# A change to a kernel

A Trainium2 kernel in raw Bass. Each change is traced through the code before it is run; then its result is given, and at the end why.

## The inputs

The reference program's inputs, by name, type and shape:

~~~text
x: float32 [8, 512, 512]
ctx_1024: float32 [8, 77, 512]
L0_ffn_w1: float32 [2048, 512]
L0_ffn_b1: float32 [2048]
L0_ffn_w2: float32 [512, 2048]
L0_ffn_b2: float32 [512]
~~~

## The kernel

This version passes the check below.

~~~python
import concourse.bass as bass
from concourse import mybir
from concourse.alu_op_type import AluOpType as ALU
from contextlib import ExitStack
ACT = mybir.ActivationFunctionType
AX = mybir.AxisListType.X
F32 = mybir.dt.float32
BF16 = mybir.dt.bfloat16
P = 128
B, S, D = 8, 512, 512
T = 77
FF = 2048
Q = S // P
K = D // P
NF = FF // P
NT = B * Q
BIG = 1.0e30
EPS_LN = 1.0e-5
EPS_Q = 1.0e-8
MAGIC = 12582912.0
TWO23 = 8388608.0
C = P // B
CW = S // C + 1
SK = T + C - 1
RW = CW + 1
LAST = S - 1 - (C - 1) * CW
PAD = C * CW
DIAG = 40.0
OUT = 128.0
def constants(np):
    p = np.arange(P)
    c = RW - np.arange(RW, dtype=np.float32)
    step = np.eye(P) + np.where((p[:, None] // C == p[None, :] // C) & (p[:, None] == p[None, :] + 1), 1 / OUT, 0)
    first = np.where(p % C == 0, 0, BIG)
    begin = np.where(p % C == C - 1, RW - 1 - LAST, 0)
    return {
        "identity": np.eye(P, dtype=np.float32),
        "walk_step": step.astype(np.float32),
        "codes": np.broadcast_to(np.concatenate([c, c + DIAG]), (P, 2 * RW)).astype(np.float32).copy(),
        "ends": np.stack([first, begin], 1).astype(np.float32),
    }
WB = 8
RECIP_BITS = float(0x7EF311C3)
I32 = mybir.dt.int32
def build(nc, x, ctx_in, w1, b1, w2, b2, identity, walk_step, codes_in, ends_in, out):
    with ExitStack() as stack:
        def sb(name, shape, dt=F32):
            return stack.enter_context(nc.sbuf_tensor(name, shape, dt))
        def sem(name):
            return stack.enter_context(nc.semaphore(name))
        big = sb("big", [P, 4 * NF * S])
        xq_store = sb("xq_store", [P, NF * S])
        w1q_store = sb("w1q_store", [P, 2 * Q * S])
        w2q_store = sb("w2q_store", [P, 2 * Q * S])
        ctx_rows = sb("ctx_rows", [P, B, D])
        ybuf = sb("ybuf", [P, 4, 512])
        ident = sb("ident", [P, P])
        identb = sb("identb", [P, P], BF16)
        walk = sb("walk", [P, P], BF16)
        codes = sb("codes", [P, 2 * RW])
        ends = sb("ends", [P, 2])
        stats = sb("stats", [P, 2, Q, 6])
        mv = sb("mv", [P, 2, Q, 2])
        small = sb("small", [P, 2, 7, Q])
        aa = sb("aa", [P, B])
        tiny = sb("tiny", [P, 1])
        magic = sb("magic", [P, 1])
        walked = sb("walked", [P, SK], BF16)
        wcodes = sb("wcodes", [P, 4, SK], BF16)
        span = sb("span", [P, 2, P])
        rmax = sb("rmax", [P, 2, Q])
        part = sb("part", [P, 8])
        ymax = sb("ymax", [P, NT + 4])
        wsc = sb("wsc", [P, 3, 20])
        bcol = sb("bcol", [P, NF + K])
        aff = sb("aff", [P, 6, NF])
        qrow = sb("qrow", [1, 8])
        qsc = sb("qsc", [P, 2, 2])
        onesr = sb("onesr", [1, P])
        hmax = sb("hmax", [P, B * 4 + 3])
        x2_dram = nc.dram_tensor("x2_dram", (B, P, Q, D), F32, kind="Internal").ap()
        h_dram = nc.dram_tensor("h_dram", (4, P, NF * S), F32, kind="Internal").ap()
        cost_dram = nc.dram_tensor("cost_dram", (B, C * (SK + 1) * CW), F32, kind="Internal").ap()
        s2_dram = nc.dram_tensor("s2_dram", (K, P), F32, kind="Internal").ap()
        b2_dram = nc.dram_tensor("b2_dram", (K, P), F32, kind="Internal").ap()
        half = 2 * NF * S
        X = big[:, 0:half].rearrange("p (b q d) -> p b q d", b=B, q=Q)
        Y2T = big[:, half:2 * half].rearrange("p (b k s) -> p b k s", b=B, k=K)
        H = big[:, :].rearrange("p (n f s) -> p n f s", n=4, f=NF)
        o = half
        R = big[:, o:o + (SK + 2) * RW]
        o += (SK + 2) * RW
        M = big[:, o:o + SK * RW]
        o += SK * RW
        COST = big[:, o:o + SK * CW]
        o += SK * CW
        L = big[:, o:o + SK * RW]
        o += SK * RW
        F = big[:, o:o + SK * RW]
        o += SK * RW
        assert o <= 2 * half
        ctxT = F[:, 0:K * B * T].rearrange("p (k n) -> p k n", k=K)
        dist = [z[:, 0:4 * PAD].rearrange("p (n s) -> p n s", n=4) for z in (R, M)]
        bbw = R[:, 4 * PAD:4 * PAD + 2 * Q * T].rearrange("p (n q i) -> p n q i", n=2, q=Q)
        tail = big[:, 2 * half - 2048:2 * half]
        spans = [tail[0:T, 264 * n:264 * n + 264].bitcast(BF16) for n in range(2)]
        path = [tail[0:T, 528 + 264 * n:792 + 264 * n].bitcast(BF16) for n in range(2)]
        HI, MID, LO = [xq_store[0:T, 2048 * n:2048 * n + 2048].bitcast(BF16).rearrange("p (b d) -> p b d", b=B)
                       for n in range(3)]
        RAW = xq_store[:, :].rearrange("p (n s) -> p n s", n=NF)
        XQ = xq_store[:, :].bitcast(BF16).rearrange("p (b k s) -> p b k s", b=B, k=K)
        HQ = xq_store[:, :].bitcast(BF16).rearrange("p (n f s) -> p n f s", n=2, f=NF)
        Y = w1q_store[:, :].rearrange("p (n q d) -> p n q d", n=2, q=Q)
        YT = w2q_store[:, :].rearrange("p (n k s) -> p n k s", n=2, k=K)
        W1 = w1q_store[:, :].bitcast(BF16).rearrange("p (k f) -> p k f", k=K)
        W2 = w2q_store[:, :].bitcast(BF16).rearrange("p (f d) -> p f d", f=NF)
        XB = w1q_store[:, :].rearrange("p (n q d) -> p n q d", n=2, q=Q)
        s2row = ctx_rows[:, 0, :]
        b2row = ctx_rows[:, 1, :]
        wqb = ybuf[:, :, :].rearrange("p n s -> p (n s)").bitcast(BF16).rearrange("p (n s) -> p n s", n=8)
        bank = [stack.enter_context(nc.psum_tensor(f"bank{n}", [P, 512], F32)) for n in range(8)]
        s_dve = sem("s_dve")
        s_way = sem("s_way")
        s_w2m = sem("s_w2m")
        s_small = sem("s_small")
        s_stat = sem("s_stat")
        s_aa = sem("s_aa")
        s_sq = sem("s_sq")
        s_e = sem("s_e")
        s_const = sem("s_const")
        s_ctx = sem("s_ctx")
        s_x = [sem(f"s_xin{b}") for b in range(B)]
        s_raw = [sem(f"s_raw{n}") for n in range(3)]
        s_zero = sem("s_zero")
        s_gz = sem("s_gz")
        s_gw = [sem(f"s_gw{n}") for n in range(2)]
        s_cost = sem("s_cost")
        s_tiny = sem("s_tiny")
        s_wmax = sem("s_wmax")
        s_ctp = sem("s_ctp")
        s_ctc = sem("s_ctc")
        s_var = sem("s_var")
        s_sd = sem("s_sd")
        s_y = sem("s_y")
        s_ytp = sem("s_ytp")
        s_ytc = sem("s_ytc")
        s_bb = sem("s_bb")
        s_d = sem("s_d")
        s_d2 = sem("s_d2")
        s_s0 = sem("s_s0")
        s_rc = sem("s_rc")
        s_c = sem("s_c")
        s_v = sem("s_v")
        s_wt = sem("s_wt")
        s_wq = sem("s_wq")
        s_wtp = sem("s_wtp")
        s_wtc = sem("s_wtc")
        s_dp = sem("s_dp")
        s_look = sem("s_look")
        s_step = sem("s_step")
        s_dsk = sem("s_dsk")
        s_dskp = sem("s_dskp")
        s_ab = sem("s_ab")
        s_path = sem("s_path")
        s_ex = sem("s_ex")
        s_hi = sem("s_hi")
        s_r1 = sem("s_r1")
        s_mid = sem("s_mid")
        s_lo = sem("s_lo")
        s_x2 = sem("s_x2")
        s_nb = sem("s_nb")
        s_y2 = sem("s_y2")
        s_y2p = sem("s_y2p")
        s_y2c = sem("s_y2c")
        s_spill = sem("s_spill")
        s_mx = sem("s_mx")
        s_mxp = sem("s_mxp")
        s_qr = sem("s_qr")
        s_qb = sem("s_qb")
        s_qs = sem("s_qs")
        s_xt = sem("s_xt")
        s_xg = sem("s_xg")
        s_xq = sem("s_xq")
        s_aff = sem("s_aff")
        s_l1 = sem("s_l1")
        s_h = sem("s_h")
        s_hm = sem("s_hm")
        s_hsp = [sem(f"s_hsp{n}") for n in range(4)]
        s_hre = [sem(f"s_hre{n}") for n in range(4)]
        s_ht = sem("s_ht")
        s_hq = sem("s_hq")
        s_xb = [sem(f"s_xb{n}") for n in range(2)]
        s_xbb = sem("s_xbb")
        s_l2 = sem("s_l2")
        s_o = sem("s_o")
        s_sum = sem("s_sum")
        s_out = [sem(f"s_out{n}") for n in range(2)]
        s_s2w = sem("s_s2w")
        s_s2r = sem("s_s2r")
        s_b1 = sem("s_b1")
        s_rows = sem("s_rows")
        s_b2w = sem("s_b2w")
        s_b2r = sem("s_b2r")
        block = stack.enter_context(nc.Block())
        x_v = x.rearrange("b (q p) d -> b p q d", p=P)
        out_v = out.rearrange("b (q p) d -> b p q d", p=P)
        w1_v = w1.rearrange("(n p) d -> p n d", p=P)
        w2_v = w2.rearrange("(n p) (h f) -> p n h f", p=P, h=4)
        order = [4, 5, 6, 7, 0, 1, 2, 3]
        @block.sync
        def _(sp):
            sp.dma_start(X[:, 0, :, :], x_v[0]).then_inc(s_x[0], 16)
            for dst, src in ((ident[:, :], identity), (ybuf[:, 0, 0:P], walk_step), (codes[:, :], codes_in),
                             (ends[:, :], ends_in)):
                sp.dma_start(dst, src).then_inc(s_const, 16)
            sp.dma_start(ctx_rows[0:T, :, :], ctx_in.rearrange("b i d -> i b d")).then_inc(s_ctx, 16)
            for b in range(1, 3):
                sp.dma_start(X[:, b, :, :], x_v[b]).then_inc(s_x[b], 16)
            for n in range(2):
                sp.dma_start(RAW[:, 8 * n:8 * n + 8, :], w1_v[:, 8 * n:8 * n + 8, :]).then_inc(s_raw[n], 16)
                sp.dma_start(X[:, 3 + n, :, :], x_v[3 + n]).then_inc(s_x[3 + n], 16)
            for b in range(5, B):
                sp.dma_start(X[:, b, :, :], x_v[b]).then_inc(s_x[b], 16)
            with nc.allow_non_contiguous_dma(reason="2048 words, off the critical path"):
                sp.dma_start(bcol[:, 0:NF], b1.rearrange("(n p) -> p n", p=P)).then_inc(s_b1, 16)
                sp.dma_start(bcol[:, NF:NF + K], b2.rearrange("(n p) -> p n", p=P)).then_inc(s_b1, 16)
            sp.wait_ge(s_zero, 1)
            for b in range(B):
                sp.dma_start(cost_dram[b, 0:C * SK * CW].rearrange("(c t) -> c t", c=C),
                             COST[C * b:C * b + C, :]).then_inc(s_gz, 16)
            sp.dma_start(cost_dram[:, C * SK * CW:].rearrange("b (o n) -> (b o) n", o=1),
                         COST[0:B, 0:C * CW]).then_inc(s_gz, 16)
            sp.wait_ge(s_gz, 16 * (B + 1))
            def read_costs(b):
                sp.wait_ge(s_gw[b % 2], 16 * (b // 2 + 1))
                sp.dma_start(COST[C * b:C * b + C, :],
                             cost_dram[b, 0:C * SK * CW].rearrange("(c t) -> c t", c=C)).then_inc(s_cost, 16)
            for b in range(B):
                sp.wait_ge(s_c, b + 1)
                skewed = cost_dram[b].rearrange("(c z) -> c z", c=C)[:, 0:T * CW]
                sp.dma_start(skewed.rearrange("c (i j) -> i c j", j=CW),
                             dist[b % 2][0:T, 3, :].rearrange("i (c j) -> i c j", j=CW)).then_inc(s_gw[b % 2], 16)
                if b >= 1:
                    read_costs(b - 1)
            read_costs(B - 1)
            sp.wait_ge(s_wq, NF)
            sp.dma_start(RAW.rearrange("p (n h) s -> p n h s", n=4), w2_v).then_inc(s_raw[2], 16)
            for b in range(B):
                sp.wait_ge(s_x2, (b + 1) * Q)
                sp.dma_start(x2_dram[b], X[:, b, :, :]).then_inc(s_spill, 16)
            sp.wait_ge(s_s2w, 16)
            sp.wait_ge(s_lo, B)
            sp.dma_start(s2row, s2_dram.rearrange("n (o p) -> o (n p)", o=1).broadcast_to([P, D])).then_inc(s_s2r, 16)
            for n in range(4):
                for g in range(4):
                    sp.wait_ge(s_h, n * NF + 4 * g + 4)
                    sp.dma_start(h_dram[n, :, g * 2048:g * 2048 + 2048],
                                 H[:, n, 4 * g:4 * g + 4, :]).then_inc(s_hsp[n], 16)
            for i in range(B):
                if i == 0:
                    sp.wait_ge(s_spill, 16 * B)
                    sp.wait_ge(s_l1, B * NF)
                if i >= 2:
                    sp.wait_ge(s_out[i % 2], 16 * (i // 2))
                sp.dma_start(XB[:, i % 2, :, :], x2_dram[order[i]]).then_inc(s_xb[i % 2], 16)
                if i == 0:
                    sp.wait_ge(s_rows, 1)
                    with nc.allow_non_contiguous_dma(reason="512 words"):
                        sp.dma_start(b2_dram.rearrange("n p -> p n"), aff[:, 1, 0:K]).then_inc(s_b2w, 16)
                    sp.wait_ge(s_b2w, 16)
                    sp.dma_start(b2row, b2_dram.rearrange("n (o p) -> o (n p)", o=1)
                                 .broadcast_to([P, D])).then_inc(s_b2r, 16)
                if i < 4:
                    for g in range(4):
                        sp.wait_ge(s_hq, 4 * i + g + 4)
                        if g == 0:
                            sp.wait_ge(s_hsp[i], 64)
                        sp.dma_start(H[:, i, 4 * g:4 * g + 4, :],
                                     h_dram[i, :, g * 2048:g * 2048 + 2048]).then_inc(s_hre[i], 16)
                if i >= 1:
                    sp.wait_ge(s_sum, Q * i)
                    sp.dma_start(out_v[order[i - 1]], XB[:, (i - 1) % 2, :, :]).then_inc(s_out[(i - 1) % 2], 16)
            for q in range(Q):
                sp.wait_ge(s_sum, Q * (B - 1) + q + 1)
                sp.dma_start(out_v[order[B - 1]][:, q, :], XB[:, (B - 1) % 2, q, :]).then_inc(s_out[(B - 1) % 2], 16)
            sp.wait_ge(s_out[0], 16 * B // 2)
            sp.wait_ge(s_out[1], 16 * (B // 2 - 1 + Q))
        @block.gpsimd
        def _(pool):
            g = nc.gpsimd
            g.memset(COST, 0.0).then_inc(s_zero, 1)
            g.memset(tiny[:, :], 1e-30).then_inc(s_tiny, 1)
            g.memset(onesr[:, :], 1.0).then_inc(s_tiny, 1)
            g.memset(magic[:, :], MAGIC).then_inc(s_tiny, 1)
            for n in range(2):
                g.memset(dist[n][0:T, 3, S:PAD], BIG).then_inc(s_tiny, 1)
            pool.wait_ge(s_const, 64)
            g.tensor_copy(identb[:, :], ident[:, :]).then_inc(s_tiny, 1)
            g.tensor_copy(walk[:, :], ybuf[:, 0, 0:P]).then_inc(s_tiny, 1)
            pool.wait_ge(s_tiny, 7)
            for b in range(B):
                t = dist[b % 2][0:T]
                pool.wait_ge(s_sq, b + 1)
                g.tensor_tensor(t[:, 2, 0:S], t[:, 0, 0:S], t[:, 2, 0:S], ALU.subtract).then_inc(s_v, 1)
                pool.wait_ge(s_v, b + 1)
                pool.wait_ge(s_rc, b + 1)
                g.tensor_tensor(t[:, 2, 0:S], t[:, 2, 0:S], t[:, 3, 0:S], ALU.mult).then_inc(s_e, 1)
            for n in range(2 * NF):
                pool.wait_ge(s_wt, n + 1)
                if n >= 8:
                    pool.wait_ge(s_wtp, n - 7)
                g.tensor_scalar(wqb[:, n % 8, :], RAW[:, n % NF, :], -MAGIC, 1.0, ALU.add,
                                ALU.mult).then_inc(s_wq, 1)
                if n == NF + 7:
                    for b in range(B):
                        pool.wait_ge(s_hi, b + 1)
                        g.tensor_tensor(ctx_rows[0:T, b, :], ctx_rows[0:T, b, :], HI[:, b, :],
                                        ALU.subtract).then_inc(s_r1, 1)
            for b in range(B):
                pool.wait_ge(s_mid, b + 1)
                g.tensor_tensor(LO[:, b, :], ctx_rows[0:T, b, :], MID[:, b, :], ALU.subtract).then_inc(s_lo, 1)
            for b in range(B):
                pool.wait_ge(s_ab, b + 1)
                if b >= 2:
                    pool.wait_ge(s_ex, Q * (b - 1))
                g.tensor_tensor(path[b % 2], spans[0], spans[1], ALU.mult).then_inc(s_path, 1)
            pool.wait_ge(s_qs, 1)
            for b in range(1, B, 2):
                pool.wait_ge(s_y2c, (b + 1) * K)
                for k in range(K):
                    ins = g.tensor_scalar(Y2T[:, b, k, :], Y2T[:, b, k, :], qsc[:, 0, 1:2], MAGIC, ALU.mult, ALU.add)
                ins.then_inc(s_xg, 1)
            pool.wait_ge(s_b2r, 16)
            for i in range(B):
                pool.wait_ge(s_xb[i % 2], 16 * (i // 2 + 1))
                for q in range(Q):
                    g.tensor_tensor(XB[:, i % 2, q, :], XB[:, i % 2, q, :], b2row, ALU.add).then_inc(s_xbb, 1)
                for q in range(Q):
                    n = i * Q + q
                    pool.wait_ge(s_xbb, n + 1)
                    pool.wait_ge(s_o, n + 1)
                    g.tensor_tensor(XB[:, i % 2, q, :], XB[:, i % 2, q, :], ybuf[:, q, :], ALU.add).then_inc(s_sum, 1)
        @block.scalar
        def _(act):
            a = nc.scalar
            ID = ACT.Identity
            for n in range(2 * K):
                act.wait_ge(s_ctp, n + 1)
                k, h = n // 2, n % 2
                a.activation(ctxT[:, k, 4 * T * h:4 * T * h + 4 * T], bank[n % 4][:, 0:4 * T], ID).then_inc(s_ctc, 1)
            def root(n, wait):
                act.wait_ge(s_var, wait)
                a.activation(small[:, n % 2, 1, :], small[:, n % 2, 0, :], ACT.Sqrt).then_inc(s_sd, 1)
            def costs(b):
                t = dist[b % 2][0:T]
                act.wait_ge(s_d, b + 1)
                if b >= 2:
                    act.wait_ge(s_c, b - 1)
                a.activation(t[:, 0, 0:S], bank[4 + b % 2][0:T, :], ACT.Relu, bias=aa[0:T, b:b + 1],
                             scale=-2.0).then_inc(s_d2, 1)
                act.wait_ge(s_d2, b + 1)
                a.activation(t[:, 1, 0:S], t[:, 0, 0:S], ACT.Sqrt, bias=tiny[0:T, :]).then_inc(s_s0, 1)
                act.wait_ge(s_s0, b + 1)
                a.activation(t[:, 2, 0:S], t[:, 1, 0:S], ACT.Square).then_inc(s_sq, 1)
            act.wait_ge(s_tiny, 7)
            root(0, 1)
            for b in range(B):
                if b >= 2:
                    act.wait_ge(s_aa, b - 1)
                a.activation(ybuf[0:T, 1 + b % 2, :], ctx_rows[0:T, b, :], ACT.Square,
                             accum_out=aa[0:T, b:b + 1]).then_inc(s_aa, 1)
            act.wait_ge(s_aa, B)
            root(1, 2)
            for b in range(B):
                if b >= 2:
                    act.wait_ge(s_d, b - 1)
                for k in range(K):
                    act.wait_ge(s_ytp, b * K + k + 1)
                    a.activation(YT[:, b % 2, k, :], bank[k][:, :], ID).then_inc(s_ytc, 1)
                if b >= 1:
                    costs(b - 1)
                if b + 2 < B:
                    root(b, b + 3)
            costs(B - 1)
            for n in range(2 * NF + 2):
                if n < 2 * NF:
                    if n == 0:
                        act.wait_ge(s_wmax, 1)
                    if n >= NF and n % 4 == 0:
                        act.wait_ge(s_wmax, 2 + (n - NF) // 4)
                    col = n if n < NF else NF + (n - NF) // 4
                    a.activation(RAW[:, n % NF, :], RAW[:, n % NF, :], ID, bias=magic[:, :],
                                 scale=wsc[:, 2, col:col + 1]).then_inc(s_wt, 1)
                m = n - 2
                if m >= 0:
                    act.wait_ge(s_wtp, m + 1)
                    src = bank[m % 2][:, 0:256].bitcast(BF16).rearrange("p (k f) -> p k f", k=4)
                    if m < NF:
                        dst = W1[:, :, m * P:m * P + P]
                    else:
                        dt_, h = (m - NF) // 4, (m - NF) % 4
                        dst = W2[:, 4 * h:4 * h + 4, dt_ * P:dt_ * P + P]
                    a.activation(dst, src, ID).then_inc(s_wtc, 1)
                if n == NF + 4:
                    act.wait_ge(s_wq, NF + 4)
                    for b in range(B):
                        a.activation(HI[:, b, :], ctx_rows[0:T, b, :], ID).then_inc(s_hi, 1)
                if n == NF + 8:
                    act.wait_ge(s_wq, NF + 8)
                    for b in range(B):
                        act.wait_ge(s_r1, b + 1)
                        a.activation(MID[:, b, :], ctx_rows[0:T, b, :], ID).then_inc(s_mid, 1)
            with nc.allow_non_contiguous_dma(reason="512 words, off the critical path"):
                act.dma_start(s2_dram.rearrange("n p -> p n"), wsc[:, 1, NF:NF + 4]).then_inc(s_s2w, 16)
            def tokens_up(b):
                a.activation(Y2T[:, b, :, :], Y2T[:, b, :, :], ID, bias=magic[:, :],
                             scale=qsc[:, 0, 1:2]).then_inc(s_xt, 1)
            root(0, B + 1)
            for b in range(B):
                act.wait_ge(s_nb, b + 1)
                if b >= 1:
                    act.wait_ge(s_y2p, K * b)
                for q in range(Q):
                    a.activation(ybuf[:, q, :], X[:, b, q, :], ID, bias=small[:, b % 2, 6, q:q + 1],
                                 scale=small[:, b % 2, 5, q:q + 1]).then_inc(s_y2, 1)
                if b + 1 < B:
                    root(b + 1, B + b + 2)
                else:
                    act.wait_ge(s_qs, 1)
                    tokens_up(0)
                for k in range(K):
                    act.wait_ge(s_y2p, b * K + k + 1)
                    a.activation(Y2T[:, b, k, :], bank[k][:, :], ID).then_inc(s_y2c, 1)
            act.wait_ge(s_y2c, B * K)
            tokens_up(2)
            act.wait_ge(s_aff, 1)
            act.wait_ge(s_spill, 16 * B)
            for n in range(B):
                if n == 2:
                    act.wait_ge(s_xq, B)
                for f in range(NF):
                    if n >= 4 and f == 0:
                        act.wait_ge(s_hsp[n - 4], 64)
                    act.wait_ge(s_l1, n * NF + f + 1)
                    if n >= 4 and f % 4 == 0:
                        act.wait_ge(s_hm, (n - 4) * 4 + f // 4 + 1)
                    a.activation(H[:, n % 4, f, :], bank[f % 8][:, :], ACT.Relu, bias=aff[:, 1, f:f + 1],
                                 scale=aff[:, 0, f:f + 1]).then_inc(s_h, 1)
                    if n * NF + f in (7, 15):
                        tokens_up(4 + 2 * (f // 8))
            act.wait_ge(s_qs, 2)
            for i in range(B):
                for g in range(4):
                    if i >= 4:
                        act.wait_ge(s_hre[i - 4], 64)
                    for f, m in [(f, 1) for f in range(4)] if i + g == 0 else [(4 * g, 4)]:
                        a.activation(H[:, i % 4, f:f + m, :], H[:, i % 4, f:f + m, :], ID,
                                     bias=magic[:, :], scale=qsc[:, 1, 1:2]).then_inc(s_ht, 1)
        @block.vector
        def _(dve):
            v = nc.vector
            chain = [0]
            def link(ins):
                chain[0] += 1
                ins.then_inc(s_dve, 1)
                dve.wait_ge(s_dve, chain[0])
            smalls = [0]
            def small_done(ins):
                smalls[0] += 1
                ins.then_inc(s_small, 1)
            def after_small():
                dve.wait_ge(s_small, smalls[0])
            def one_bn(b, q, src, base):
                v.bn_stats(stats[:, b % 2, q, :], src).then_inc(s_stat, 1)
            def rsqrt_step(b, n):
                m = small[:, b % 2]
                after_small()
                if n == 0:
                    small_done(v.reciprocal(m[:, 2, :], m[:, 1, :]))
                elif n == 1:
                    small_done(v.tensor_tensor(m[:, 3, :], m[:, 2, :], m[:, 2, :], ALU.mult))
                elif n == 2:
                    small_done(v.tensor_tensor(m[:, 3, :], m[:, 3, :], m[:, 0, :], ALU.mult))
                elif n == 3:
                    small_done(v.tensor_scalar(m[:, 3, :], m[:, 3, :], -0.5, 1.5, ALU.mult, ALU.add))
                else:
                    small_done(v.tensor_tensor(m[:, 5, :], m[:, 2, :], m[:, 3, :], ALU.mult))
            def variance(b, n):
                dve.wait_ge(s_stat, n)
                for q in range(Q):
                    v.bn_aggr(mv[:, b % 2, q, :], stats[:, b % 2, q, :]).then_inc(s_small, 1)
                smalls[0] += Q
                after_small()
                v.tensor_scalar(small[:, b % 2, 0, :], mv[:, b % 2, :, 1], EPS_LN, None, ALU.add).then_inc(s_var, 1)
            def w1_max(n):
                if n % 8 == 0:
                    dve.wait_ge(s_raw[n // 8], 16)
                v.tensor_reduce(wsc[:, 0, n:n + 1], RAW[:, n, :], AX, ALU.max,
                                apply_absolute_value=True).then_inc(s_dve, 1)
                chain[0] += 1
            for b in range(B + 4):
                p = b - 1
                if b < B:
                    dve.wait_ge(s_x[b], 16)
                for q in range(Q):
                    if b < B:
                        v.bn_stats(stats[:, b % 2, q, :], X[:, b, q, :]).then_inc(s_stat, 1)
                    if 0 <= p < B:
                        if q == 0:
                            dve.wait_ge(s_sd, p + 1)
                        rsqrt_step(p, q)
                if 0 <= p < B:
                    rsqrt_step(p, 4)
                    m = small[:, p % 2]
                    after_small()
                    small_done(v.tensor_tensor(m[:, 4, :], m[:, 5, :], m[:, 5, :], ALU.mult))
                if b < B:
                    variance(b, Q * (b + 1))
                if 0 <= p < B:
                    if p >= 2:
                        dve.wait_ge(s_ytp, K * (p - 1))
                    for q in range(Q):
                        v.tensor_scalar(Y[:, p % 2, q, :], X[:, p, q, :], mv[:, p % 2, q, 0:1], m[:, 5, q:q + 1],
                                        ALU.subtract, ALU.mult).then_inc(s_y, 1)
                    after_small()
                    small_done(v.tensor_tensor(m[:, 4, :], m[:, 4, :], mv[:, p % 2, :, 1], ALU.mult))
                if b - 3 >= 0 and b - 3 < B:
                    n = b - 3
                    t = dist[n % 2][0:T]
                    dve.wait_ge(s_s0, n + 1)
                    if n >= 2:
                        dve.wait_ge(s_gw[n % 2], 16 * (n // 2))
                    v.tensor_scalar(t[:, 3, 0:S].bitcast(I32), t[:, 1, 0:S].bitcast(I32), -1.0, RECIP_BITS, ALU.mult,
                                    ALU.add).then_inc(s_rc, 1)
                if 3 <= b < 11:
                    w1_max(2 * (b - 3))
                if 0 <= p < B:
                    after_small()
                    if p >= 2:
                        dve.wait_ge(s_d, p - 1)
                    v.tensor_scalar(bbw[:, p % 2, :, :], m[:, 4, :].unsqueeze(2).broadcast_to([P, Q, T]), -0.5 * D,
                                    None, ALU.mult).then_inc(s_bb, 1)
                if 3 <= b < 11:
                    w1_max(2 * (b - 3) + 1)
                if b - 3 >= 0 and b - 3 < B:
                    dve.wait_ge(s_e, n + 1)
                    v.scalar_tensor_tensor(out=t[:, 3, 0:S], in0=t[:, 1, 0:S], scalar=2.0, in1=t[:, 2, 0:S],
                                           op0=ALU.mult, op1=ALU.add).then_inc(s_c, 1)
            dve.wait_ge(s_dve, chain[0])
            link(v.tensor_scalar(wsc[:, 1, 0:NF], wsc[:, 0, 0:NF], EPS_Q, 1.0 / 127.0, ALU.max, ALU.mult))
            v.reciprocal(wsc[:, 2, 0:NF], wsc[:, 1, 0:NF]).then_inc(s_wmax, 1)
            def row(t, a, n):
                return R[:, t * RW + a:t * RW + a + n]
            left = [C * (i // C) + (i % C - 1) % C for i in range(32)]
            for n in range(2):
                dve.wait_ge(s_gw[n], 16 * B // 2)
            link(v.memset(R[:, 0:2 * RW], BIG))
            link(v.tensor_copy(R[:, 0:1], ends[:, 0:1]))
            R3 = R.rearrange("p (t j) -> p t j", j=RW)
            L3 = L.rearrange("p (t j) -> p t j", j=RW)
            F3 = F.rearrange("p (t j) -> p t j", j=RW)
            v.memset(L3[:, :, 0:1], 0.0).then_inc(s_dve, 1)
            v.memset(F3[:, :, 0:1], OUT).then_inc(s_dve, 1)
            chain[0] += 2
            v.tensor_tensor(M[:, 0:CW], row(0, 1, CW), row(0, 0, CW), ALU.min).then_inc(s_dp, 1)
            dve.wait_ge(s_cost, 16 * B)
            for t in range(SK):
                dve.wait_ge(s_dp, 1 + 3 * t)
                v.tensor_tensor_scan(row(t + 1, 1, CW), M[:, t * CW:t * CW + CW], COST[:, t * CW:t * CW + CW],
                                     row(t + 1, 0, 1), ALU.min, ALU.add).then_inc(s_dp, 1)
                v.tensor_tensor(F3[:, t, 1:RW], row(t, 0, CW), row(t, 1, CW), ALU.is_le).then_inc(s_dve, 1)
                dve.wait_ge(s_dp, 2 + 3 * t)
                if t + 1 < SK:
                    v.tensor_tensor(M[:, (t + 1) * CW:(t + 2) * CW], row(t + 1, 1, CW), row(t + 1, 0, CW),
                                    ALU.min).then_inc(s_dp, 1)
                    v.stream_shuffle(row(t + 2, 0, 1), row(t + 1, CW, 1), left).then_inc(s_dp, 1)
                v.tensor_tensor(L3[:, t, 1:RW], row(t + 1, 0, CW), M[:, t * CW:t * CW + CW],
                                ALU.is_lt).then_inc(s_dve, 1)
            chain[0] += 2 * SK
            dve.wait_ge(s_dve, chain[0])
            N3 = M.rearrange("p (t j) -> p t j", j=RW)
            def way_on(k, n):
                e = SK - k * WB
                a = max(e - WB, 0)
                if e <= 0:
                    return
                if n == 0:
                    v.scalar_tensor_tensor(out=F3[:, a:e, 1:RW], in0=F3[:, a:e, 1:RW], scalar=DIAG + 1,
                                           in1=codes[:, 1:RW].unsqueeze(1).broadcast_to([P, e - a, CW]),
                                           op0=ALU.mult, op1=ALU.add).then_inc(s_way, 1)
                elif n == 1:
                    dve.wait_ge(s_way, 3 * k + 1)
                    v.scalar_tensor_tensor(out=F3[:, a:e, 1:RW], in0=L3[:, a:e, 1:RW], scalar=0.0,
                                           in1=F3[:, a:e, 1:RW], op0=ALU.is_equal, op1=ALU.mult).then_inc(s_way, 1)
                else:
                    dve.wait_ge(s_way, 3 * k + 2)
                    v.tensor_tensor_scan(M[:, a * RW:e * RW], L[:, a * RW:e * RW], F[:, a * RW:e * RW], OUT,
                                         ALU.mult, ALU.add).then_inc(s_way, 1)
            def w2_max(j):
                n, i = j // 11, j % 11
                if n >= K:
                    return
                col = wsc[:, :, NF + n:NF + n + 1]
                if j == 0:
                    dve.wait_ge(s_raw[2], 16)
                if i < 8:
                    if i == 0 and n:
                        dve.wait_ge(s_w2m, 10 * n)
                    v.tensor_reduce(part[:, i:i + 1], RAW[:, 4 * n + i // 2, 256 * (i % 2):256 * (i % 2) + 256], AX,
                                    ALU.max, apply_absolute_value=True).then_inc(s_w2m, 1)
                elif i == 8:
                    dve.wait_ge(s_w2m, 10 * n + 8)
                    v.tensor_reduce(col[:, 0, :], part[:, :], AX, ALU.max).then_inc(s_w2m, 1)
                elif i == 9:
                    dve.wait_ge(s_w2m, 10 * n + 9)
                    v.tensor_scalar(col[:, 1, :], col[:, 0, :], EPS_Q, 1.0 / 127.0, ALU.max,
                                    ALU.mult).then_inc(s_w2m, 1)
                else:
                    dve.wait_ge(s_w2m, 10 * n + 10)
                    v.reciprocal(col[:, 2, :], col[:, 1, :]).then_inc(s_wmax, 1)
            for n in range(3):
                way_on(0, n)
            both = codes[:, :].rearrange("p (n j) -> p n j", n=2)
            junk = COST[:, 0:2 * RW].rearrange("p (n j) -> p n j", n=2)
            for n in range(SK):
                t = SK - 1 - n
                if n:
                    dve.wait_ge(s_step, n)
                if n % WB == 0:
                    dve.wait_ge(s_way, 3 * (n // WB) + 3)
                at = ends[:, 1:2] if n == 0 else bank[6][:, t:t + 1]
                v.scalar_tensor_tensor(out=junk, in0=both, scalar=at,
                                       in1=N3[:, t, :].unsqueeze(1).broadcast_to([P, 2, RW]), op0=ALU.is_equal,
                                       op1=ALU.mult, accum_out=walked[:, t:t + 1]).then_inc(s_look, 1)
                if n % WB < 3:
                    way_on(n // WB + 1, n % WB)
                else:
                    w2_max((WB - 3) * (n // WB) + n % WB - 3)
            dve.wait_ge(s_look, SK)
            link(v.tensor_copy(wcodes[:, 0, SK - 1:SK], ends[:, 1:2]))
            link(v.tensor_copy(wcodes[:, 0, 0:SK - 1], bank[6][:, 0:SK - 1]))
            link(v.tensor_scalar(wcodes[:, 1, :], wcodes[:, 0, :], DIAG + 0.5, -DIAG, ALU.is_ge, ALU.mult))
            link(v.tensor_tensor(wcodes[:, 2, :], wcodes[:, 0, :], wcodes[:, 1, :], ALU.add))
            link(v.tensor_scalar(wcodes[:, 1, :], walked[:, :], DIAG + 0.5, -DIAG - 1, ALU.is_ge, ALU.mult))
            v.tensor_tensor(wcodes[:, 3, :], walked[:, :], wcodes[:, 1, :], ALU.add).then_inc(s_dsk, 1)
            dve.wait_ge(s_dskp, 1)
            link(v.tensor_copy(span[0:T, :, :], bank[7][0:T, 0:2 * P].rearrange("p (n c) -> p n c", n=2)))
            def on_path(b):
                c3 = codes[0:T, 1:RW].unsqueeze(1).broadcast_to([T, C, CW])
                sp3 = span[0:T, :, :].rearrange("p n (c b) -> p n b c", b=B)
                if b >= 1:
                    dve.wait_ge(s_path, b)
                for n, op in ((0, ALU.is_ge), (1, ALU.is_le)):
                    ins = v.tensor_tensor(spans[n].rearrange("p (c j) -> p c j", c=C), c3,
                                          sp3[:, n, b, :].unsqueeze(2).broadcast_to([T, C, CW]), op)
                ins.then_inc(s_ab, 1)
            on_path(0)
            on_path(1)
            for b in range(B + 1):
                p = b - 1
                m = small[:, p % 2]
                if b >= 2:
                    dve.wait_ge(s_y2, Q * (b - 1))
                for q in range(Q):
                    n = b * Q + q
                    if b < B:
                        dve.wait_ge(s_ex, n + 1)
                        v.tensor_tensor_reduce(X[:, b, q, :], bank[4 + n % 4][:, :], X[:, b, q, :], 1.0, -3.0e38,
                                               ALU.add, ALU.max, rmax[:, b % 2, q:q + 1]).then_inc(s_x2, 1)
                    if p >= 0:
                        if q == 0:
                            dve.wait_ge(s_sd, B + p + 1)
                        rsqrt_step(p, q)
                for q in range(Q):
                    if b < B:
                        dve.wait_ge(s_x2, b * Q + q + 1)
                        v.bn_stats(stats[:, b % 2, q, :], X[:, b, q, :]).then_inc(s_stat, 1)
                    if p >= 0 and q == 0:
                        rsqrt_step(p, 4)
                    elif p >= 0 and q == 1:
                        after_small()
                        v.scalar_tensor_tensor(out=m[:, 6, :], in0=mv[:, p % 2, :, 0], scalar=-1.0, in1=m[:, 5, :],
                                               op0=ALU.mult, op1=ALU.mult).then_inc(s_nb, 1)
                        small_done(v.tensor_tensor(m[:, 4, :], rmax[:, p % 2, :], mv[:, p % 2, :, 0], ALU.subtract))
                    elif p >= 0 and q == 2:
                        after_small()
                        small_done(v.tensor_tensor(ymax[:, p * Q:p * Q + Q], m[:, 4, :], m[:, 5, :], ALU.mult))
                if b < B:
                    variance(b, Q * (B + b + 1))
                if b + 2 < B:
                    on_path(b + 2)
            after_small()
            def step_size(n, src):
                v.tensor_reduce(ymax[:, NT + n:NT + n + 1], src, AX, ALU.max).then_inc(s_mx, 1)
                dve.wait_ge(s_mxp, n + 1)
                link(v.tensor_reduce(qrow[:, 0:1], bank[7][0:1, 0:P], AX, ALU.max))
                link(v.tensor_scalar(qrow[:, 1:2], qrow[:, 0:1], EPS_Q, 1.0 / 255.0, ALU.max, ALU.mult))
                v.reciprocal(qrow[:, 2:3], qrow[:, 1:2]).then_inc(s_qr, 1)
                dve.wait_ge(s_qb, n + 1)
                v.tensor_copy(qsc[:, n, :], bank[6][:, 0:2]).then_inc(s_qs, 1)
                dve.wait_ge(s_qs, n + 1)
            def on_grid(dst, bias, scale, t, done):
                link(v.reciprocal(t[0], scale))
                link(v.tensor_tensor(t[0], bias, t[0], ALU.mult))
                link(v.scalar_tensor_tensor(out=t[1], in0=t[0], scalar=-1.0, in1=t[0], op0=ALU.mult, op1=ALU.max))
                link(v.tensor_scalar(t[2], t[1], TWO23, TWO23, ALU.add, ALU.subtract))
                link(v.tensor_tensor(t[3], t[1], t[2], ALU.subtract))
                link(v.scalar_tensor_tensor(out=t[3], in0=t[1], scalar=TWO23, in1=t[3], op0=ALU.is_ge, op1=ALU.mult))
                link(v.tensor_tensor(t[2], t[2], t[3], ALU.add))
                link(v.tensor_scalar(t[0], t[0], 0.0, 2.0, ALU.is_ge, ALU.mult))
                link(v.scalar_tensor_tensor(out=t[2], in0=t[0], scalar=-1.0, in1=t[2], op0=ALU.add, op1=ALU.mult))
                v.tensor_tensor(dst, t[2], scale, ALU.mult).then_inc(done, 1)
            step_size(0, ymax[:, 0:NT])
            def tokens_down(b):
                dve.wait_ge(s_xg if b % 2 else s_xt, b // 2 + 1)
                v.tensor_scalar(XQ[:, b, :, :], Y2T[:, b, :, :], MAGIC, 0.0, ALU.subtract, ALU.max).then_inc(s_xq, 1)
            dve.wait_ge(s_wtp, 2 * NF)
            tokens_down(0)
            link(v.tensor_scalar(aff[:, 0, :], wsc[:, 1, 0:NF], qsc[:, 0, 0:1], None, ALU.mult))
            dve.wait_ge(s_b1, 32)
            on_grid(aff[:, 1, :], bcol[:, 0:NF], aff[:, 0, :], [aff[:, 2 + i, :] for i in range(4)], s_aff)
            for b in range(1, B):
                tokens_down(b)
            for n in range(B * 4 - 1):
                dve.wait_ge(s_h, 4 * n + 4)
                tb, g = n // 4, n % 4
                v.tensor_reduce(hmax[:, n:n + 1], H[:, tb % 4, 4 * g:4 * g + 4, :].rearrange("p f s -> p (f s)"), AX,
                                ALU.max).then_inc(s_hm, 1)
            for f in range(NF - 4, NF):
                dve.wait_ge(s_h, (B - 1) * NF + f + 1)
                n = B * 4 - 1 + f - (NF - 4)
                v.tensor_reduce(hmax[:, n:n + 1], H[:, (B - 1) % 4, f, :], AX, ALU.max).then_inc(s_hm, 1)
            dve.wait_ge(s_hm, B * 4 + 3)
            step_size(1, hmax[:, :])
            link(v.tensor_scalar(aff[:, 0, 0:K], wsc[:, 1, NF:NF + K], qsc[:, 1, 0:1], None, ALU.mult))
            on_grid(aff[:, 1, 0:K], bcol[:, NF:NF + K], aff[:, 0, 0:K], [aff[:, 2 + i, 0:K] for i in range(4)], s_rows)
            dve.wait_ge(s_s2r, 16)
            def hidden(i):
                for g in range(4):
                    if i >= 2 and g == 0:
                        dve.wait_ge(s_l2, Q * (i - 1))
                    for f, m in [(f, 1) for f in range(4)] if i + g == 0 else [(4 * g, 4)]:
                        dve.wait_ge(s_ht, f + 1 if m == 1 else 4 * i + g + 4)
                        v.tensor_scalar(HQ[:, i % 2, f:f + m, :], H[:, i % 4, f:f + m, :], MAGIC, 255.0,
                                        ALU.subtract, ALU.min).then_inc(s_hq, 1)
            hidden(0)
            link(v.tensor_scalar(s2row, s2row, qsc[:, 1, 0:1], None, ALU.mult))
            for i in range(B):
                if i + 1 < B:
                    hidden(i + 1)
                for q in range(Q):
                    n = i * Q + q
                    dve.wait_ge(s_l2, n + 1)
                    if n >= 4:
                        dve.wait_ge(s_sum, n - 3)
                    v.tensor_tensor(ybuf[:, q, :], bank[n % 4][:, :], s2row, ALU.mult).then_inc(s_o, 1)
        @block.tensor
        def _(pe):
            t = nc.tensor
            pe.wait_ge(s_ctx, 16)
            pe.wait_ge(s_const, 64)
            for n in range(2 * K):
                k, h = n // 2, n % 2
                if n >= 4:
                    pe.wait_ge(s_ctc, n - 3)
                for j in range(4):
                    last = t.transpose(bank[n % 4][:, T * j:T * j + T],
                                       ctx_rows[0:T, 4 * h + j, k * P:k * P + P], ident[0:T, 0:T])
                last.then_inc(s_ctp, 1)
            def turn(b):
                for k in range(K):
                    if b == 0 and k == 0:
                        pe.wait_ge(s_ctc, 2 * K)
                    if b >= 1:
                        pe.wait_ge(s_ytc, (b - 1) * K + k + 1)
                    for q in range(Q):
                        if k == 0:
                            pe.wait_ge(s_y, b * Q + q + 1)
                        last = t.transpose(bank[k][:, q * P:q * P + P], Y[:, b % 2, q, k * P:k * P + P], ident[:, :])
                    last.then_inc(s_ytp, 1)
            def distances(b):
                d = bank[4 + b % 2][0:T, :]
                pe.wait_ge(s_ytc, (b + 1) * K)
                if b >= 2:
                    pe.wait_ge(s_d2, b - 1)
                pe.wait_ge(s_bb, b + 1)
                for k in range(K):
                    t.matmul(d, ctxT[:, k, b * T:b * T + T], YT[:, b % 2, k, :], start=(k == 0), stop=False)
                for q in range(Q):
                    last = t.matmul(d[:, q * P:q * P + P], bbw[:, b % 2, q, :], ident[:, :], start=False,
                                    stop=(q == Q - 1))
                last.then_inc(s_d, 1)
            for b in range(B):
                turn(b)
                if b >= 1:
                    distances(b - 1)
            distances(B - 1)
            def turn_weights(n, k):
                if k == 0:
                    pe.wait_ge(s_wq, n + 1)
                    if n == 0:
                        pe.wait_ge(s_ytc, B * K)
                    if n >= 2:
                        pe.wait_ge(s_wtc, n - 1)
                ins = t.transpose(bank[n % 2][:, 64 * k:64 * k + 64].bitcast(BF16), wqb[:, n % 8, k * P:k * P + P],
                                  identb[:, :])
                if k == 3:
                    ins.then_inc(s_wtp, 1)
            for n in range(NF):
                for k in range(4):
                    turn_weights(n, k)
            for n in range(SK - 1):
                c = SK - 1 - n
                pe.wait_ge(s_look, n + 1)
                t.matmul(bank[6][:, c - 1:c], walk[:, :], walked[:, c:c + 1], start=True, stop=True).then_inc(s_step, 1)
                if n >= 31:
                    turn_weights(NF + (n - 31) // 4, (n - 31) % 4)
            for j in range(SK - 1 - 31, 4 * NF):
                turn_weights(NF + j // 4, j % 4)
            pe.wait_ge(s_dsk, 1)
            for n in range(2):
                for c in range(C):
                    last = t.matmul(bank[7][0:T, n * P + c * B:n * P + c * B + B], wcodes[:, 2 + n, c:c + T],
                                    identb[:, c:c + C * (B - 1) + 1:C], start=True, stop=True)
            last.then_inc(s_dskp, 1)
            def gather(b):
                pe.wait_ge(s_path, b + 1)
                pe.wait_ge(s_lo, b + 1)
                for q in range(Q):
                    n = b * Q + q
                    if n == 0:
                        pe.wait_ge(s_d2, B)
                    if n >= 4:
                        pe.wait_ge(s_x2, n - 3)
                    for part_, first in ((HI, True), (MID, False), (LO, False)):
                        last = t.matmul(bank[4 + n % 4][:, :], path[b % 2][:, q * P:q * P + P], part_[:, b, :],
                                        start=first, stop=(part_ is LO))
                    last.then_inc(s_ex, 1)
            def turn2(b):
                for k in range(K):
                    if b == 0 and k == 0:
                        pe.wait_ge(s_wtc, 2 * NF)
                    if b >= 1:
                        pe.wait_ge(s_y2c, (b - 1) * K + k + 1)
                    for q in range(Q):
                        if k == 0:
                            pe.wait_ge(s_y2, b * Q + q + 1)
                        last = t.transpose(bank[k][:, q * P:q * P + P], ybuf[:, q, k * P:k * P + P], ident[:, :])
                    last.then_inc(s_y2p, 1)
            def spread(n):
                pe.wait_ge(s_mx, n + 1)
                t.transpose(bank[7][0:1, 0:P], ymax[:, NT + n:NT + n + 1], ident[:, :]).then_inc(s_mxp, 1)
                pe.wait_ge(s_qr, n + 1)
                t.matmul(bank[6][:, 0:2], onesr[:, :], qrow[:, 1:3], start=True, stop=True).then_inc(s_qb, 1)
            gather(0)
            for b in range(B):
                if b + 1 < B:
                    gather(b + 1)
                else:
                    pe.wait_ge(s_x2, B * Q)
                    spread(0)
                turn2(b)
            pe.wait_ge(s_qs, 1)
            pe.wait_ge(s_y2c, B * K)
            for b in range(B):
                pe.wait_ge(s_xq, b + 1)
                for f in range(NF):
                    n = b * NF + f
                    if n >= 8:
                        pe.wait_ge(s_h, n - 7)
                    for k in range(K):
                        last = t.matmul(bank[f % 8][:, :], W1[:, k, f * P:f * P + P], XQ[:, b, k, :],
                                        start=(k == 0), stop=(k == K - 1))
                    last.then_inc(s_l1, 1)
            pe.wait_ge(s_h, B * NF)
            spread(1)
            for g in range(4):
                for q in range(Q):
                    for f in range(4 * g, 4 * g + 4):
                        if q == 0:
                            pe.wait_ge(s_hq, f + 1 if g == 0 else g + 4)
                        last = t.matmul(bank[q][:, :], HQ[:, 0, f, q * P:q * P + P], W2[:, f, :],
                                        start=(f == 0), stop=(f == NF - 1))
                    if g == 3:
                        last.then_inc(s_l2, 1)
            for i in range(1, B):
                for q in range(Q):
                    n = i * Q + q
                    pe.wait_ge(s_o, n - 3)
                    for f in range(NF):
                        if q == 0 and f % 4 == 0:
                            pe.wait_ge(s_hq, 4 * i + f // 4 + 4)
                        last = t.matmul(bank[n % 4][:, :], HQ[:, i % 2, f, q * P:q * P + P], W2[:, f, :],
                                        start=(f == 0), stop=(f == NF - 1))
                    last.then_inc(s_l2, 1)
_INS = ["x", "ctx_1024", "L0_ffn_w1", "L0_ffn_b1", "L0_ffn_w2", "L0_ffn_b2"]
def kernel(**inputs):
    import numpy as np
    import concourse.bacc as bacc
    from concourse.bass_utils import run_bass_kernel_spmd as run
    nc = bacc.Bacc("TRN2", target_bir_lowering=False, num_devices=1, dynamic_dma_scratch_size=1024)
    arrays, args = {}, []
    for name in _INS:
        arrays[f"in_{name}"] = np.ascontiguousarray(inputs[name])
    for name, a in constants(np).items():
        arrays[f"const_{name}"] = a
    for name, a in arrays.items():
        args.append(nc.dram_tensor(name, a.shape, mybir.dt.from_np(a.dtype), kind="ExternalInput").ap())
    out = nc.dram_tensor("out_0", (B, S, D), F32, kind="ExternalOutput").ap()
    build(nc, *args, out)
    r = run(nc, [arrays], core_ids=[0])
    return r.results[0]["out_0"]
~~~

## The check

Each version is built for the chip and then run in the instruction-level simulator with its race detector on. The run must end, and the outputs must be finite and agree with the reference within bounds. A version can fail by a data race, a semaphore race, a deadlock, NaN or inf, wrong values, a read of memory that it has not written, or a refusal by the build. The simulator fills memory that was never written with NaN and refuses most reads of bytes that still belong to an earlier tile.

## Change 1, to the kernel above

~~~diff
--- before.py
+++ after.py
@@ -311,14 +311,15 @@
                     pool.wait_ge(s_wtp, n - 7)
                 g.tensor_scalar(wqb[:, n % 8, :], RAW[:, n % NF, :], -MAGIC, 1.0, ALU.add,
                                 ALU.mult).then_inc(s_wq, 1)
-                if n == NF + 7:
-                    for b in range(B):
+                if n in (NF + 3, NF + 7):
+                    for b in range(n - NF - 3, n - NF + 1):
                         pool.wait_ge(s_hi, b + 1)
                         g.tensor_tensor(ctx_rows[0:T, b, :], ctx_rows[0:T, b, :], HI[:, b, :],
                                         ALU.subtract).then_inc(s_r1, 1)
-            for b in range(B):
-                pool.wait_ge(s_mid, b + 1)
-                g.tensor_tensor(LO[:, b, :], ctx_rows[0:T, b, :], MID[:, b, :], ALU.subtract).then_inc(s_lo, 1)
+                if n in (NF + 11, NF + 15):
+                    for b in range(n - NF - 11, n - NF - 7):
+                        pool.wait_ge(s_mid, b + 1)
+                        g.tensor_tensor(LO[:, b, :], ctx_rows[0:T, b, :], MID[:, b, :], ALU.subtract).then_inc(s_lo, 1)
             for b in range(B):
                 pool.wait_ge(s_ab, b + 1)
                 if b >= 2:
@@ -382,30 +383,39 @@
                 if b + 2 < B:
                     root(b, b + 3)
             costs(B - 1)
-            for n in range(2 * NF + 2):
-                if n < 2 * NF:
-                    if n == 0:
-                        act.wait_ge(s_wmax, 1)
-                    if n >= NF and n % 4 == 0:
-                        act.wait_ge(s_wmax, 2 + (n - NF) // 4)
-                    col = n if n < NF else NF + (n - NF) // 4
-                    a.activation(RAW[:, n % NF, :], RAW[:, n % NF, :], ID, bias=magic[:, :],
-                                 scale=wsc[:, 2, col:col + 1]).then_inc(s_wt, 1)
-                m = n - 2
-                if m >= 0:
-                    act.wait_ge(s_wtp, m + 1)
-                    src = bank[m % 2][:, 0:256].bitcast(BF16).rearrange("p (k f) -> p k f", k=4)
-                    if m < NF:
-                        dst = W1[:, :, m * P:m * P + P]
-                    else:
-                        dt_, h = (m - NF) // 4, (m - NF) % 4
-                        dst = W2[:, 4 * h:4 * h + 4, dt_ * P:dt_ * P + P]
-                    a.activation(dst, src, ID).then_inc(s_wtc, 1)
-                if n == NF + 4:
+            def weights(n):
+                if n >= NF and n % 4 == 0:
+                    act.wait_ge(s_wmax, 2 + (n - NF) // 4)
+                col = n if n < NF else NF + (n - NF) // 4
+                a.activation(RAW[:, n % NF, :], RAW[:, n % NF, :], ID, bias=magic[:, :],
+                             scale=wsc[:, 2, col:col + 1]).then_inc(s_wt, 1)
+            def turned(m):
+                act.wait_ge(s_wtp, m + 1)
+                src = bank[m % 4][:, 0:256].bitcast(BF16).rearrange("p (k f) -> p k f", k=4)
+                if m < NF:
+                    dst = W1[:, :, m * P:m * P + P]
+                else:
+                    dt_, h = (m - NF) // 4, (m - NF) % 4
+                    dst = W2[:, 4 * h:4 * h + 4, dt_ * P:dt_ * P + P]
+                a.activation(dst, src, ID).then_inc(s_wtc, 1)
+            act.wait_ge(s_wmax, 1)
+            for n in range(NF + 2):
+                if n < NF:
+                    weights(n)
+                if n >= 2:
+                    turned(n - 2)
+            for t in range(5):
+                if t < 4:
+                    for n in range(NF + 4 * t, NF + 4 * t + 4):
+                        weights(n)
+                if t == 0:
                     act.wait_ge(s_wq, NF + 4)
                     for b in range(B):
                         a.activation(HI[:, b, :], ctx_rows[0:T, b, :], ID).then_inc(s_hi, 1)
-                if n == NF + 8:
+                else:
+                    for n in range(NF + 4 * t - 4, NF + 4 * t):
+                        turned(n)
+                if t == 1:
                     act.wait_ge(s_wq, NF + 8)
                     for b in range(B):
                         act.wait_ge(s_r1, b + 1)
@@ -800,9 +810,9 @@
                     pe.wait_ge(s_wq, n + 1)
                     if n == 0:
                         pe.wait_ge(s_ytc, B * K)
-                    if n >= 2:
-                        pe.wait_ge(s_wtc, n - 1)
-                ins = t.transpose(bank[n % 2][:, 64 * k:64 * k + 64].bitcast(BF16), wqb[:, n % 8, k * P:k * P + P],
+                    if n >= 4:
+                        pe.wait_ge(s_wtc, n - 3)
+                ins = t.transpose(bank[n % 4][:, 64 * k:64 * k + 64].bitcast(BF16), wqb[:, n % 8, k * P:k * P + P],
                                   identb[:, :])
                 if k == 3:
                     ins.then_inc(s_wtp, 1)
@@ -853,10 +863,11 @@
                 pe.wait_ge(s_qr, n + 1)
                 t.matmul(bank[6][:, 0:2], onesr[:, :], qrow[:, 1:3], start=True, stop=True).then_inc(s_qb, 1)
             gather(0)
-            for b in range(B):
-                if b + 1 < B:
-                    gather(b + 1)
-                else:
+            gather(1)
+            for b in range(B):
+                if b + 2 < B:
+                    gather(b + 2)
+                elif b == B - 1:
                     pe.wait_ge(s_x2, B * Q)
                     spread(0)
                 turn2(b)
~~~

### Trace

1. Diff inventory.
   - Pool: the `s_r1` subtractions on `ctx_rows`/`HI` split over n = NF+3 and NF+7. The `LO` subtractions (`s_mid`, `s_lo`) move from after the loop to n = NF+11 and NF+15.
   - Scalar: the weight loop becomes `weights(n)` and `turned(m)`. W1 keeps lag 2; W2 runs in groups of four with a group of lag. The PSUM source becomes `bank[m % 4]`. The HI copies sit at t=0 and the MID copies at t=1.
   - Tensor: `turn_weights` uses `bank[n % 4]` and waits `s_wtc >= n - 3` from n = 4.
   - Tensor: `gather` now runs two batches ahead of `turn2`.

2. Pool ranges, with NF = 16 and B = 8. n=19 gives `range(0, 4)` and n=23 gives `range(4, 8)`. n=27 gives 27-16-11 = 0 up to 4, and n=31 gives 4 up to 8. All eight batches are served once and in order, so `s_r1`, `s_mid` and `s_lo` keep their counts of 8.

3. Can the n=19 wait on `s_hi` deadlock? Scalar at t=0 issues weights 16 to 19, waits `s_wq >= 20`, then makes all eight HI copies. Pool issues wq 19 before it waits on `s_hi`; that wq needs `s_wtp >= 12`, which is the W1 phase. For MID, scalar waits `s_wq >= 24`: wq 23 needs `s_wt >= 24` (weights 20 to 23 precede at t=1) and `s_wtp >= 16`. The `s_r1` waits 1 to 8 are met by the n=19 and n=23 blocks, which need only HI. The `s_mid` waits at n=27 and n=31 need t=1 only. No cycle.

4. Aliases in `xq_store`. HI is words 0 to 2047, which are RAW rows 0 to 3, free after `s_wq >= 20`. MID is rows 4 to 7, free after `s_wq >= 24`. LO is words 4096 to 6143, rows 8 to 11. Batches 0 to 3 of LO cover rows 8 and 9, and batches 4 to 7 cover rows 10 and 11.

5. Does LO overwrite a row still being read? At n=27 pool has issued wq 24 to 27, the readers of rows 8 to 11, and then writes rows 8 and 9. Pool's own waits by then reach `s_wt >= 28`, `s_wtp >= 20` and `s_mid`, none of which implies `s_wq >= 26`. So this write after read rests on the order within Pool alone. The Trainium skill (GPSIMD Engine Reference) says that core k serves the same 16 partitions of each instruction and starts the next when its own share is finished. Its warning concerns partitions that another core wrote; here reader and writer both start at partition 0, so in each partition each row is handled by one core, reads first. Does the detector accept such an order? On DVE the passing code writes `m[:, 4, :]` for p before any wait that implies the `bbw` read of p-2 has ended: `s_d >= p - 1` is waited later in that iteration. That supports acceptance for in-order engines, though not on Pool itself.

6. Other parties on rows 8 to 11. DVE `w2_max` reads them before `s_wmax` reaches 4, and weights 24 waits for 4. Scalar's in-place write is covered by `s_wt`. The values of `ctx_rows` for LO come through `s_r1`, scalar, then `s_mid`, as does MID. SP writes `s2row` after `s_lo >= 8`, still after every LO read.

7. Banks. For n >= 4, `turn_weights(n)` waits for `turned(n-4)`, the previous user of `bank[n % 4]`. n=0 waits `s_ytc >= 32`, so banks 2 and 3 are drained of YT transposes before n = 2, 3. `turn2(0)` waits `s_wtc >= 32`. The walk uses bank 6. Four 64-word pieces fill the 256 words that `turned` reads. `wqb` reuse is untouched. No same-bank overlap appears.

8. Could the walk lock up with grouped scalar work? SK = 92. The `s_wmax` increments for W2 come at j = 10, 21, 32, 43, which are DVE steps 19, 36, 53, 70. PE starts weight 16+w at iteration 31+4w.
   - w=0, iteration 31: needs weights 16 (step 19) and `s_wtc >= 13`, from W1.
   - w=4, iteration 47: needs wq 20 (step 36) and `turned(16)`, whose transpose ended at iteration 34. Scalar's t=1 wait for `s_wmax` 3 ends at step 36.
   - w=8, iteration 63: needs step 53 and `turned(20)` in t=2, after weights 24 to 27; transpose 20 ended at iteration 50.
   - w=11, iteration 75: `turned(23)`, also in t=2, with its transpose ended at iteration 62.
   - w=12, iteration 79: step 70 and `turned(24)` in t=3.
   - w=15 after the loop: `turned(27)` in t=3, transpose 27 ended at iteration 78.
   t=4 turns 28 to 31. Every dependency points backwards, so this does not lock.

9. W1 phase: the loop of 18 trips issues weights 0 to 15 and turned 0 to 15. `s_wmax >= 1` is hoisted ahead. Turned 14 and 15 no longer stand behind the W2 load. PE needs `s_wtc >= n-3`, looser than before and matched by four banks.

10. Gather order. Before `turn2(0)`, `gather(2)` needs `on_path(2)`, at the end of DVE iteration 0, and `s_x2 >= 8`, from iteration 1. Iteration 1 waits `s_sd >= 9`, given by `root(0, 9)`, with no `turn2` transpose involved. In general `gather(b+2)` needs DVE iteration b+1: `s_y2 >= 4b`, meaning scalar's batch b-1, which waits for `turn2(b-2)`. It also needs `root(b, ...)`, issued right after that batch's y2. PE has already issued `turn2(b-1)`. For b=5, `gather(7)` needs `turn2(3)` on that chain. Closed.

11. Does the earlier gather disturb buffers? `path[b % 2]` is rewritten only after `s_ex >= 4(b-1)`; banks 4 to 7 wait `s_x2 >= n-3`. `path` and `spans` lie in `tail`, the same words as Y2T batch 7, which scalar writes only after `turn2(7)`, behind all gathers. b=6 does neither branch; b=7 waits `s_x2 >= 32` and runs `spread(0)`. `s_mx` needs scalar's y2(6), hence `turn2(5)`, issued before the spread, so `s_mx` and `s_qs` still arrive.

12. Forecast. The riskiest new access is the LO write over RAW rows 8 and 9 at n=27 behind wq 24 and 25; Pool's in-order work per core on its own partitions closes it. All counts, banks and waits agree, and the arithmetic is unchanged. A pass is expected, with a remaining chance of a race report on that access.

Verdict before the run: it passes the check (chance of passing: 85 in 100).

### Result

The version failed with a data race.

~~~text
RaceCondition: Single-core race (core 0)
WRITE(xq_store) without proper synchronization with prior op READ(xq_store) which is Pool instruction #62, but this WRITE is only synchronized with Pool instructions through #61.
Prior Instruction I-379 :  PL TensorScalarPtr wait:S[s_wtp]>=17 out=[dt.bfloat16@ybuf_set:[[4096, 128], [1, 512]]] in=[dt.float32@xq_store_set+4096:[[8192, 128], [1, 512]], -12582912, 1] op0=AluOpType.add reverse0=False op1=AluOpType.mult reverse1=False apply_transpose=False is_tensor_scalar_addr=False is_scalar_tensor_tensor=False is_tensor_tensor_scan=False negate_second_output=False  update:S[s_wq]++1
Current Instruction I-390 :  PL TensorTensor wait:S[s_mid]>=1 out=[dt.bfloat16@xq_store_set+8192:[[16384, 77], [1, 512]]] in=[dt.float32@ctx_rows_set:[[4096, 77], [1, 512]], dt.bfloat16@xq_store_set+4096:[[16384, 77], [1, 512]]] op=AluOpType.subtract  update:S[s_lo]++1
~~~

## Trying a fix

Step 5 named this access. Instruction #62 is wq 24 (`S[s_wtp]>=17`), reading `xq_store_set+4096`; the write is `LO[:, 0, :]`, bf16 offset 8192, with `s_mid` covering only through #61. The moved `LO` blocks need a completion wait on `s_wq` for wq 24 to 27.

~~~diff
--- before.py
+++ after.py
@@ -318,4 +318,5 @@
                                         ALU.subtract).then_inc(s_r1, 1)
                 if n in (NF + 11, NF + 15):
+                    pool.wait_ge(s_wq, NF + 12)
                     for b in range(n - NF - 11, n - NF - 7):
                         pool.wait_ge(s_mid, b + 1)
~~~

Count 28 includes wq 24 to 27, so every read of rows 8 to 11 has ended before either `LO` block writes. Pool has issued wq 27 ahead of the first such wait, so it cannot lock, and no count changes. Increments 29 to 32 come from the same queue after the counted ones. The remaining risk is a later race that this one hid, in the two-batch gather lead or the four banks; the trace's orders hold there. Chance of passing: 90 in 100.

The patched version passed the check.

The run confirms that the `s_wq` wait removes the reported race with nothing further behind it; the patched version was not run on a chip. The patch removes the race that the checker reports by a real completion wait, though by the argument below a chip would not need it. It holds `LO` 0 and 1 for an `s_wq` count of 28 where 25 would do, and `LO` 2 and 3 where 26 would do; at n = 31 the wait is already met. "`s_mid` covering only through #61" is wrong: `s_mid` reaches wq 23; Pool's `s_wt` 28 brings the rest.

## Why change 1 failed

The message gives the deciding rule: Pool issue order does not close a write after a read. Before the change, `LO` came after the loop, where `s_wt` 32 stood behind scalar's wait `s_wtp >= 29`, hence wq 0 to 28. By the GPSIMD page of the Trainium skill a chip would not be harmed: one core serves each partition and finishes its share of the read first. Not run on a chip.

The trace in hindsight. Step 5 found the exact pair and rightly said that no wait "implies `s_wq >= 26`". It then closed it with "each row is handled by one core, reads first" and with a DVE example. The argument by cores is sound for the chip, but it assumed that the checker credits Pool order.

The DVE example was misread and supports nothing. Before DVE writes `m[:, 4, :]` for p, it has waited in `after_small()` and at `dve.wait_ge(s_sd, p + 1)` for DVE instructions issued after the `bbw` read of p-2. The message counts such a wait as covering every earlier instruction of that engine, so that read was already proved finished.

Pool's own code pointed the other way. `pool.wait_ge(s_v, b + 1)` and `pool.wait_ge(s_xbb, n + 1)` separate dependent Pool instructions on identical partitions. They guard reads after writes, so they warn rather than prove. The stronger sign was never computed: the old version had a semaphore chain to wq 28. The move cut it, and so did scalar's grouping, since `turned(28)` no longer comes before weights 31. Step 12 repeated the assumption and gave 85. Step 8's DVE steps 19, 36, 53 and 70 hold.

To carry over. When a Pool write onto an aliased buffer is moved earlier, or the work of another engine that its waits rest on is regrouped, compute the highest earlier Pool reader that some semaphore wait proves finished. In this checker, Pool program order did not count for a write after a read, even on the same partitions.
